# A change to a kernel

A Trainium2 kernel in raw Bass. Each change is traced through the code before it is run; then its result is given, and at the end why.

## The inputs

From the reference program:

~~~python
kernel_name = 'mk_prb_d2_jaxref_r8_9b33fd'
~~~

The reference program's inputs, by name, type and shape:

~~~text
L0_attn_x: float32 [16, 256, 128]
L0_attn_proj_mat: float32 [8, 128]
L0_attn_wq: float32 [128, 128]
L0_attn_bq: float32 [128]
L0_attn_wk: float32 [128, 128]
L0_attn_bk: float32 [128]
L0_attn_wv: float32 [128, 128]
L0_attn_bv: float32 [128]
L0_attn_wo: float32 [128, 128]
L0_attn_bo: float32 [128]
L0_attn_ln1_g: float32 [128]
L0_attn_ln1_b: float32 [128]
L0_attn_w1: float32 [128, 512]
L0_attn_b1: float32 [512]
L0_attn_w2: float32 [512, 128]
L0_attn_b2: float32 [128]
L0_attn_ln2_g: float32 [128]
L0_attn_ln2_b: float32 [128]
L0_ffn_Wqkv: float32 [6, 128, 3072]
L0_ffn_q_scale: float32 [6, 64]
L0_ffn_k_scale: float32 [6, 64]
L0_ffn_Wo: float32 [6, 1024, 128]
L0_ffn_ln_g: float32 [6, 128]
L0_ffn_ln_b: float32 [6, 128]
L0_ffn_W1: float32 [6, 128, 682]
L0_ffn_b1: float32 [6, 682]
L0_ffn_W2: float32 [6, 341, 128]
L0_ffn_b2: float32 [6, 128]
L1_attn_attention_mask: int32 [8, 512]
L1_attn_Wq: float32 [128, 128]
L1_attn_bq: float32 [128]
L1_attn_Wk: float32 [128, 128]
L1_attn_bk: float32 [128]
L1_attn_Wv: float32 [128, 128]
L1_attn_bv: float32 [128]
L1_attn_Wd: float32 [128, 128]
L1_attn_bd: float32 [128]
L1_attn_gamma: float32 [128]
L1_attn_beta: float32 [128]
L1_ffn_W_gate: float32 [128, 8]
L1_ffn_W_in: float32 [8, 128, 512]
L1_ffn_b_in: float32 [8, 512]
L1_ffn_W_out: float32 [8, 512, 128]
L1_ffn_b_out: float32 [8, 128]
~~~

## The kernel

This version passes the check below. Parts that the changes do not touch are left out, as marked.

~~~python
from contextlib import ExitStack
import numpy as np
import concourse.bass as bass
from concourse import mybir
F32 = mybir.dt.float32
F32R = mybir.dt.float32r
BF16 = mybir.dt.bfloat16
I32 = mybir.dt.int32
ALU = mybir.AluOpType
ACT = mybir.ActivationFunctionType
AX = mybir.AxisListType.X
B, N, D = 16, 256, 128
P = 128
DEPTH, HEADS, DH, WIN = 6, 16, 64, 32
INNER = HEADS * DH
# ... lines 16 to 18 left out
NW = N // WIN
QKVW = 3 * INNER
SCL = QKVW
RAWW = QKVW + 4 * DH
# ... lines 23 to 40 left out
        self.live = not isinstance(self.n, int) or 0 <= self.n < NTURN
# ... lines 42 to 45 left out
        self.n, self.live = self.m.n * 4 + self.k, self.m.live
def layers_phase(nc, layer_qk, layer_w, consts, XF):
    ctx = ExitStack()
    with ctx:
# ... lines 50 to 56 left out
        ROT = sb("rotary", [P, 2, 2, 2, DH])
        CS = sb("rotary_scaled", [P, 2, 2, 2, DH])
        XHI = [sb(f"x_shifted_hi{i}", [P, N], F32R) for i in range(2)]
        XLO = [sb(f"x_shifted_lo{i}", [P, N], F32R) for i in range(2)]
# ... lines 61 to 63 left out
        QT = sb("q_t", [P, NC_, N])
# ... lines 65 to 67 left out
        VT = sb("v_tokens", [P, 2, 2, NC_, DH])
        V2 = sb("v_by_window", [P, NW, 2, NC_, DH])
        O = sb("attn_out", [P, 512])
        OT = sb("attn_out_t", [P, NC_, N])
# ... lines 72 to 75 left out
        ZS, ZC, XN = sb("y_shifted", [P, N]), sb("y_centered", [P, N]), sb("y_normed", [P, N])
        DG = sb("rstd_diag", [P, 2, P])
        ZQ = DG
        GG = sb("gate", [P, HCH, N])
        NMX = sb("neg_max", [P, 8], F32R)
        SM, RS = sb("row_sum", [P, 8]), sb("row_rsum", [P, 8])
# ... lines 82 to 89 left out
        TP, S, A, X = ps("ps_qk_t"), ps("ps_scores"), ps("ps_attention"), ps("ps_tail")
        W1B = (PJ[1][:, 0:512], PJ[1][:, 512:1024], X[:])
# ... lines 92 to 100 left out
        wo_half, wo_mm, resid1, zs_built, mean_mm, centered, z_sq, var_mm = (sem(x) for x in (
            "wo_half", "wo_mm", "resid1", "zs_built", "mean_mm", "centered", "z_sq", "var_mm"))
# ... lines 103 to 107 left out
        QK_PIECES = ((0, 0, 0), (0, 1, 1), (1, 0, 0), (1, 1, 1))
# ... lines 109 to 120 left out
        def _(sp):
# ... lines 122 to 133 left out
            def tile0(m):
# ... lines 135 to 138 left out
                for h in range(2):
                    k = DH * h
                    sp.dma_start(V2[k + WIN:k + DH, 0, h], VT[0:WIN, 0, h]).then_inc(v2_in, 16)
                    for w in range(1, 4):
                        sp.dma_start(V2[k:k + DH, w, h], VT[WIN * (w - 1):WIN * (w + 1), 0, h]).then_inc(v2_in, 16)
            def tile1(m):
# ... lines 145 to 148 left out
                for h in range(2):
                    k = DH * h
                    sp.dma_start(V2[k + WIN:k + DH, 4, h], VT[0:WIN, 1, h]).then_inc(v2_in, 16)
                    sp.dma_start(V2[k:k + WIN, 4, h], V2[k + WIN:k + DH, 3, h]).then_inc(v2_in, 16)
                    for w in range(1, 4):
                        sp.dma_start(V2[k:k + DH, 4 + w, h], VT[WIN * (w - 1):WIN * (w + 1), 1, h]).then_inc(v2_in, 16)
# ... lines 155 to 173 left out
        def _(pe):
# ... lines 175 to 230 left out
            def score(g):
                if not g.live:
                    return
                base = TILE0 - WIN if g.t == 0 else HALO
                after(pe, exped, g.n)
                mm(S[:].rearrange("p (c k) -> p c k", k=P), IDR[:], MASKR[:, g.t:g.t + 1, :].broadcast_to([P, 4, P]), start=True, stop=False,
                   skip_group_check=True)
                pe.wait_ge(qt_out, g.n + 1)
                pe.wait_ge(kt_out, g.n * 2 + 2)
                if g.t == 1:
                    pe.wait_ge(halo, g.m.n * 2 + g.half + 1)
                for c in range(4):
                    for w in range(4):
                        q, k = g.t * P + WIN * w, base + WIN * w
                        last = mm(S[WIN * w:WIN * w + WIN, c * P:(c + 1) * P], QT[:, 4 * g.half + c, q:q + WIN],
                                  KD[:, :, 4 * g.half + c, k:k + 2 * WIN], start=False, stop=True, skip_group_check=True)
                last.then_inc(scores, 1)
            def shift(g):
                if g.live:
                    pe.wait_ge(nmax, g.n + 1)
                    mm(S[:].rearrange("p (a e) -> p a e", e=DH), IDR[:], NMX[:].unsqueeze(2).broadcast_to((P, 8, DH)), start=False, stop=True,
                       skip_group_check=True).then_inc(shifted, 1)
            def probs_t(g):
                if g.live:
                    pe.wait_ge(exped, g.n + 1)
                    after(pe, ot_out, g.n)
                    for c in range(4):
                        last = nc.tensor.transpose(A[:, c * P:(c + 1) * P], E[:, g.k % 2, c * P:(c + 1) * P], IDENT[:])
                    last.then_inc(pt_mm, 1)
            def pv(g):
                if not g.live:
                    return
                pe.wait_ge(pt_out, g.n + 1)
                pe.wait_ge(v2_in, g.m.n * V2DMA + (V2TILE0 if g.t == 0 else V2DMA))
                for c in range(4):
                    for w in range(4):
                        o = c * P
                        last = mm(A[WIN * w:WIN * w + WIN, o:o + P], PT[:, o + WIN * w:o + WIN * w + WIN],
                                  V2[:, 4 * g.t + w, :, 4 * g.half + c, :], start=True, stop=True)
                last.then_inc(pv_mm, 1)
            def out_t(g):
                if g.live:
                    pe.wait_ge(o_norm, g.n + 1)
                    for c in range(4):
                        last = nc.tensor.transpose(A[:, c * P:(c + 1) * P], O[:, c * P:(c + 1) * P], IDENT[:])
                    last.then_inc(ot_mm, 1)
            def wo_first(m):
                if m.live:
                    pe.wait_ge(ot_out, m.n * 4 + 4)
                    pe.wait_ge(resid2, m.n + (B - 1))
                    for c in range(4):
                        last = mm(X[:, 0:N], W[:, O_WO + c * P:O_WO + (c + 1) * P], OT[:, c, :], start=(c == 0), stop=False)
                    last.then_inc(wo_half, 1)
            def wo_second(m):
                if m.live:
                    for c in range(4, NC_):
                        last = mm(X[:, 0:N], W[:, O_WO + c * P:O_WO + (c + 1) * P], OT[:, c, :], start=False, stop=(c == NC_ - 1))
                    last.then_inc(wo_mm, 1)
# ... lines 289 to 295 stand in the diff
                    pe.wait_ge(z_sq, m.n + 1)
                    for t in range(2):
                        last = mm(X[:, 2 * t:2 * t + 2], ZQ[:, t, :], MEAN[:, 0:2], start=True, stop=True)
                    last.then_inc(var_mm, 1)
            def rstd_rows(m, projected):
                if m.live:
                    pe.wait_ge(diag, m.n + 1)
                    if projected.live:
                        pe.wait_ge(resid1, projected.n + 1)
                    mm(X[:, 0:N], MEAN[:], DG[:].rearrange("p a b -> p (a b)"), start=True, stop=True).then_inc(bc_mm, 1)
            def hidden(m, j):
                for r in range(2):
                    k = r * HCH + j
                    last = mm(W1B[j][:, r * N:(r + 1) * N], W[:, O_W1 + k * P:O_W1 + (k + 1) * P], XN[:], start=True, stop=True)
                last.then_inc(w1_mm, 1)
            def hidden01(m, front):
                if m.live:
                    pe.wait_ge(affine, m.n + 1)
                    pe.wait_ge(rot, front.n * 8 + 4 if front.live else NTURN * 8)
                    hidden(m, 0)
                    hidden(m, 1)
            def hidden2(m, varied):
                if m.live:
                    if varied.live:
                        pe.wait_ge(arg_ln, varied.n + 1)
                    hidden(m, 2)
            def mix(m):
                if m.live:
                    pe.wait_ge(hid, m.n * HCH + HCH)
                    for j in range(HCH):
                        last = mm(X[:, 0:N], W[:, O_W2 + j * P:O_W2 + (j + 1) * P], GG[:, j, :], start=(j == 0), stop=(j == HCH - 1))
                    last.then_inc(w2_mm, 1)
            def first():
                q0(Batch(0, 0))
            def turn(layer, j):
                now, n1, n2 = Batch(layer, j), Batch(layer, j + 1), Batch(layer, j + 2)
                w, e, h = Batch(layer, j - 1), Batch(layer, j - 2), Batch(layer, j - 3)
                gt, gs, ga = ([Group(layer, j, s - d) for s in range(4)] for d in (1, 2, 3))
                score(gs[0])
                probs_t(ga[0])
                q_t(gt[0])
                if j == B - 1 and more(layer):
                    pe.wait_ge(split, layer * 6 + 10)
                k0(n1)
                shift(gs[0])
                pv(ga[0])
                k_t(gt[0])
                rstd_rows(h, e)
                out_t(ga[0])
                v1(now, n1)
                score(gs[1])
                probs_t(ga[1])
                q_t(gt[1])
                q1(n1)
                mean(e)
                shift(gs[1])
                pv(ga[1])
                k_t(gt[1])
                out_t(ga[1])
                if j == 3 and (not isinstance(layer, int) or layer > 0):
                    pe.wait_ge(w_in, layer * 16 + 16)
                hidden01(h, n1)
                variance(e)
                score(gs[2])
                probs_t(ga[2])
                q_t(gt[2])
                hidden2(h, e)
                shift(gs[2])
                pv(ga[2])
                k_t(gt[2])
                k1(n1, h)
                mix(h)
                out_t(ga[2])
                if j == B - 1 and more(layer):
                    pe.wait_ge(split, layer * 6 + 12)
                v0(n1)
                score(gs[3])
                probs_t(ga[3])
                q_t(gt[3])
                if j == B + 1 and more(layer):
                    pe.wait_ge(wo_in, layer * 16 + 32)
                wo_first(w)
                shift(gs[3])
                pv(ga[3])
                k_t(gt[3])
                if j == B - 2 and more(layer):
                    pe.wait_ge(split, layer * 6 + 8)
                q0(n2)
                out_t(ga[3])
                wo_second(w)
            pe.wait_ge(const_in, 48)
            pe.wait_ge(setup, NSETUP)
            pe.wait_ge(wo_in, 16)
            pe.wait_ge(w_in, 16)
            pe.wait_ge(split, 6)
            turns(pe, first, turn)
        @block.scalar
        def _(act):
            a = nc.scalar.activation
            def high_part(m):
                if m.live:
                    after(act, proj_v, m.n * 2 - 2)
                    act.wait_ge(resid2, m.n + 1)
                    a(XHI[m.p][0:64, :], XF[0:64, m.b, :], ACT.Copy).then_inc(x_hi, 1)
                    a(XHI[m.p][64:P, 1:N], XF[64:P, m.b, 0:N - 1], ACT.Copy).then_inc(x_hi, 1)
            def square(m, i):
                if m.live:
                    act.wait_ge(proj_qk, m.n * 4 + i + 1)
                    after(act, sumsq, m.n * 4 + i)
                    a(SQ[:], PJ[i % 2][:], ACT.Square).then_inc(squared, 1)
# ... lines 406 to 411 left out
            def k_t_out(g):
                if not g.live:
                    return
                base = TILE0 if g.t == 0 else TILE1
                act.wait_ge(tk_mm, g.n + 1)
                after(act, scores, g.n - 3)
                if g.t == 0:
                    after(act, halo, g.m.n * 2 - 1 + g.half)
                for h in range(2):
                    r = slice(DH * h, DH * h + DH)
                    a(KD[r, h, 4 * g.half:4 * g.half + 4, base:base + P], TP[r, :].rearrange("p (c k) -> p c k", k=P),
                      ACT.Copy).then_inc(kt_out, 1)
            def halo_copy(m, half):
                if m.live:
                    act.wait_ge(kt_out, m.n * 8 + 2 * half + 2)
                    after(act, scores, m.n * 4 - 1 + half)
                    a(KD[:, :, 4 * half:4 * half + 4, HALO:HALO + WIN], KD[:, :, 4 * half:4 * half + 4, HALO - WIN:HALO],
                      ACT.Copy).then_inc(halo, 1)
            def exps(g):
                if g.live:
                    act.wait_ge(shifted, g.n + 1)
                    after(act, pt_mm, g.n - 1)
                    after(act, esum, g.n - 1)
                    a(E[:, g.k % 2, :], S[:], ACT.Exp, scale=8.0).then_inc(exped, 1)
            def probs_t_out(g):
                if g.live:
                    act.wait_ge(pt_mm, g.n + 1)
                    after(act, pv_mm, g.n)
                    a(PT[:], A[:], ACT.Copy).then_inc(pt_out, 1)
            def out_t_out(g):
                if g.live:
                    act.wait_ge(ot_mm, g.n + 1)
                    after(act, wo_half if g.half == 0 else wo_mm, g.m.n)
                    a(OT[:, 4 * g.half:4 * g.half + 4, g.t * P:(g.t + 1) * P], A[:].rearrange("p (c k) -> p c k", k=P),
                      ACT.Copy).then_inc(ot_out, 1)
            def values_out(m, t):
                if m.live:
                    act.wait_ge(proj_v, m.n * 2 + t + 1)
                    after(act, v2_in, m.n * V2DMA - V2DMA + V2TILE0 if t == 0 else m.n * V2DMA)
                    a(VT[:, t].rearrange("p h c e -> p (h c e)"), PJ[0][:], ACT.Copy).then_inc(v_out, 1)
            def centered_sq(m):
                if m.live:
                    act.wait_ge(centered, m.n + 1)
                    a(ZQ[:].rearrange("p t k -> p (t k)"), ZC[:], ACT.Square).then_inc(z_sq, 1)
            def scale_bias(m):
                if m.live:
                    act.wait_ge(normed, m.n + 1)
                    a(XN[:], XN[:], ACT.Identity, scale=W[:, O_VEC + V_G:O_VEC + V_G + 1],
                      bias=W[:, O_VEC + V_B:O_VEC + V_B + 1]).then_inc(affine, 1)
            def gate(m, j):
                if m.live:
                    if j == 0:
                        after(act, w2_mm, m.n)
                    act.wait_ge(w1_mm, m.n * HCH + j + 1)
                    a(GG[:, j, :], W1B[j][:, N:2 * N], ACT.Gelu,
                      bias=W[:, O_VEC + V_B1 + HCH + j:O_VEC + V_B1 + HCH + j + 1]).then_inc(gated, 1)
            def first():
                act.sem_inc(resid2, B)
                high_part(Batch(0, 0))
                square(Batch(0, 0), 0)
            def turn(layer, j):
                now, n1, n2 = Batch(layer, j), Batch(layer, j + 1), Batch(layer, j + 2)
                e, h = Batch(layer, j - 2), Batch(layer, j - 3)
                gt, gs, ga = ([Group(layer, j, s - d) for s in range(4)] for d in (1, 2, 3))
# ... lines 476 to 483 stand in the diff
                    act.wait_ge(w_in, layer * 16 + 16)
                scale_bias(h)
# ... lines 486 to 494 stand in the diff
                probs_t_out(ga[2])
# ... lines 496 to 502 stand in the diff
                out_t_out(ga[2])
                values_out(n1, 0)
                probs_t_out(ga[3])
                q_t_out(gt[3])
                exps(gs[3])
                halo_copy(now, 1)
                k_t_out(gt[3])
                square(n2, 0)
                out_t_out(ga[3])
            act.wait_ge(setup, NSETUP)
            act.wait_ge(w_in, 16)
            turns(act, first, turn)
        @block.gpsimd
        def _(pool):
            tt = nc.gpsimd.tensor_tensor
            def low_part(m, before):
                if not m.live:
                    return
                pool.wait_ge(x_hi, m.n * 2 + 2)
                after(pool, proj_v, m.n * 2 - 2)
                after(pool, before[0], before[1])
                tt(XLO[m.p][0:64, :], XF[0:64, m.b, :], XHI[m.p][0:64, :].bitcast(F32), ALU.subtract).then_inc(x_lo, 1)
                tt(XLO[m.p][64:P, 1:N], XF[64:P, m.b, 0:N - 1], XHI[m.p][64:P, 1:N].bitcast(F32), ALU.subtract).then_inc(x_lo, 1)
                pool.wait_ge(x_lo, m.n * 2 + 2)
            def add_terms(m, i):
                if m.live:
                    u = U[m.p][:, i // 2, i % 2, :]
                    pool.wait_ge(rot, m.n * 8 + 2 * i + 2)
                    tt(u, u, TB[:], ALU.add).then_inc(added, 1)
            def scale(m, k):
                if not m.live:
                    return
                t, half = k // 2, k % 2
                pool.wait_ge(added, m.n * 4 + 2 * t + 2)
                pool.wait_ge(rn, m.n + 1)
                u = U[m.p][:, t, :, 512 * half:512 * half + 512].rearrange("p x (h e) -> p x h e", e=DH)
                r = RN[m.p][:, 0:64].rearrange("p (j h) -> p j h", h=HEADS)[:, 2 * t:2 * t + 2, 8 * half:8 * half + 8]
                tt(u, u, r.unsqueeze(3).broadcast_to((P, 2, 8, DH)), ALU.mult).then_inc(scaled, 1)
            def first():
                low_part(Batch(0, 0), (setup, 0))
            def turn(layer, j):
                now, n1, n2 = Batch(layer, j), Batch(layer, j + 1), Batch(layer, j + 2)
                scale(now, 0)
                add_terms(n1, 0)
                scale(now, 1)
                add_terms(n1, 1)
                scale(now, 2)
                add_terms(n1, 2)
                low_part(n2, (added, n1.n * 4 + 3))
                scale(now, 3)
                add_terms(n1, 3)
            nc.gpsimd.memset(V2[:], 0.0).then_inc(setup, 1)
            nc.gpsimd.memset(KD[:], 0.0).then_inc(setup, 1)
            pool.wait_ge(setup, NSETUP)
            turns(pool, first, turn)
        @block.vector
        def _(dve):
            tt, stt, ts, cp = nc.vector.tensor_tensor, nc.vector.scalar_tensor_tensor, nc.vector.tensor_scalar, nc.vector.tensor_copy
            dve.wait_ge(const_in, 48)
            cp(MASKR[:].rearrange("p a b -> p (a b)"), TB[:, 0:2 * P]).then_inc(setup, 1)
            cp(IDR[:], IDENT[:]).then_inc(setup, 1)
            nc.vector.memset(MEAN[:], 1.0 / D).then_inc(setup, 1)
            nc.vector.memset(ZS[:], 0.0).then_inc(setup, 1)
            nc.vector.memset(ARG[:], 1.0).then_inc(setup, 1)
            nc.vector.memset(TINY[:], 1e-24).then_inc(setup, 1)
            dve.wait_ge(setup, 8)
            for i in range(2):
                cp(XHI[i][64:P, 0:1], ZS[64:P, 0:1]).then_inc(setup, 1)
                cp(XLO[i][64:P, 0:1], ZS[64:P, 0:1]).then_inc(setup, 1)
            dve.wait_ge(setup, NSETUP)
            def divide(layer, x, sem, used):
                o = slice(x * INNER, (x + 1) * INNER)
                dve.wait_ge(raw_in, layer * 16 + 16)
                after(dve, sem, used)
                cp(HI[:, o], RAW[:, o]).then_inc(split, 1)
                dve.wait_ge(split, layer * 6 + 2 * x + 1)
                tt(LO[:, o], RAW[:, o], HI[:, o].bitcast(F32), ALU.subtract).then_inc(split, 1)
            def tables(layer):
                dve.wait_ge(raw_in, layer * 16 + 16)
                scl = RAW[:, SCL:SCL + 4 * DH].rearrange("p (u x) -> p u x", u=1).broadcast_to([P, 2, 4 * DH])
                tt(CS[:].rearrange("p t a b e -> p t (a b e)"), ROT[:].rearrange("p t a b e -> p t (a b e)"), scl, ALU.mult).then_inc(cs_built, 1)
                dve.wait_ge(cs_built, layer + 1)
# ... lines 585 to 600 stand in the diff
                if m.live:
                    dve.wait_ge(squared, m.n * 4 + i + 1)
                    if i == 0:
                        after(dve, arg_qk, m.n)
                    nc.vector.reduce_sum(SS[:, 16 * i:16 * i + 16], SQ[:].rearrange("p (h e) -> p h e", e=DH), AX).then_inc(sumsq, 1)
            def row_max(g):
                if g.live:
                    dve.wait_ge(scores, g.n + 1)
                    nc.vector.tensor_reduce(NMX[:], S[:].rearrange("p (a e) -> p a e", e=DH), AX, ALU.max, negate=True).then_inc(nmax, 1)
            def row_sum(g):
                if g.live:
                    dve.wait_ge(exped, g.n + 1)
                    nc.vector.reduce_sum(SM[:], E[:, g.k % 2, :].rearrange("p (a e) -> p a e", e=DH), AX).then_inc(esum, 1)
                    dve.wait_ge(esum, g.n + 1)
                    nc.vector.reciprocal(RS[:], SM[:]).then_inc(rsum, 1)
            def norm_out(g):
                if g.live:
                    dve.wait_ge(pv_mm, g.n + 1)
                    after(dve, ot_mm, g.n)
                    dve.wait_ge(rsum, g.n + 1)
                    tt(O[:].rearrange("p (a e) -> p a e", e=DH), A[:].rearrange("p (a e) -> p a e", e=DH),
                       RS[:].unsqueeze(2).broadcast_to((P, 8, DH)), ALU.mult).then_inc(o_norm, 1)
            def variance_arg(m):
                if m.live:
                    dve.wait_ge(var_mm, m.n + 1)
                    ts(ARG[:, 64:66], X[:, 0:4].rearrange("p (t u) -> p t u", u=2)[:, :, 0], 1e-5, 1.0 / (D * D), ALU.add, ALU.mult).then_inc(arg_ln, 1)
            def newton(m, e):
                if not m.live and not e.live:
                    return
                if m.live:
                    dve.wait_ge(sumsq, m.n * 4 + 4)
                    tt(ARG[:, 0:64], SS[:], TINY[:, 0:1].broadcast_to((P, 64)), ALU.max).then_inc(arg_qk, 1)
                if e.live:
                    dve.wait_ge(arg_ln, e.n + 1)
                if m.live:
                    dve.wait_ge(arg_qk, m.n + 1)
                yi = YR[:].bitcast(I32)
                for k in range(CH):
                    if k > 0:
                        dve.wait_ge(chain, m.n * CH + k)
                    if k == 0:
                        ins = ts(yi, ARG[:].bitcast(I32), 1, None, ALU.arith_shift_right)
                    elif k == 1:
                        ins = ts(yi, yi, -1.0, RSQRT_SEED, ALU.mult, ALU.add)
                    elif k % 3 == 2:
                        ins = tt(RT[:], YR[:], YR[:], ALU.mult)
                    elif k % 3 == 0:
                        ins = stt(RT[:], RT[:], -0.5, ARG[:], ALU.mult, ALU.mult)
                    elif k < CH - 1:
                        ins = stt(YR[:], RT[:], 1.5, YR[:], ALU.add, ALU.mult)
                    else:
                        after(dve, scaled, m.n * 4 - 4 if m.live else (m.n - 1) * 4 if m.n <= NTURN + 1 else NTURN * 4)
                        ins = stt(RN[m.p][:], RT[:], 1.5, YR[:], ALU.add, ALU.mult).then_inc(rn, 1)
                    if k < CH - 1:
                        ins.then_inc(chain, 1)
                    else:
                        dve.sem_inc(chain, 1)
            def rstd_diag(m, turned):
                if m.live:
                    dve.wait_ge(rn, turned.n + 1)
                    after(dve, bc_mm, m.n)
                    tt(DG[:], IDENT[:].unsqueeze(1).broadcast_to((P, 2, P)), RN[turned.p][:, 64:66].unsqueeze(2).broadcast_to((P, 2, P)),
                       ALU.mult).then_inc(diag, 1)
# ... lines 664 to 678 stand in the diff
                    dve.wait_ge(bc_mm, m.n + 1)
                    dve.wait_ge(centered, m.n + 1)
                    tt(XN[:], ZC[:], X[:, 0:N], ALU.mult).then_inc(normed, 1)
            def glu(m, j):
                if m.live:
                    dve.wait_ge(gated, m.n * HCH + j + 1)
                    stt(GG[:, j, :], W1B[j][:, 0:N], W[:, O_VEC + V_B1 + j:O_VEC + V_B1 + j + 1], GG[:, j, :],
                        ALU.add, ALU.mult).then_inc(hid, 1)
            def finish(m):
                if m.live:
                    dve.wait_ge(w2_mm, m.n + 1)
                    stt(XF[:, m.b, :], X[:, 0:N], W[:, O_VEC + V_B2:O_VEC + V_B2 + 1], XF[:, m.b, :], ALU.add, ALU.add).then_inc(resid2, 1)
# ... lines 691 to 728 stand in the diff
                newton(n1, e)
                rstd_diag(e, n1)
            tables(0)
            for x in range(3):
                divide(0, x, proj_v, 0)
            turns(dve, lambda: None, turn)
BLK = 512
NBLK = B * N // BLK
RH, RD, RM = 16, 8, 128
ROUND = 12582912.0
TWO_PI = 6.2831850
CHAIN = 11
NORM_STEPS = 15
A_WQ, A_WK, A_WV, A_WO, A_W1, A_W2 = 0, 128, 256, 384, 512, 1024
A_BV, A_VEC = 1536, 1664
(AV_BQ, AV_BK, AV_BO, AV_G1, AV_B1, AV_G2, AV_B2, AV_BH, AV_BOUT) = (0, 1, 2, 3, 4, 5, 6, 7, 11)
AW = A_VEC + 12
def layer_norm(nc, S, tag):
    class LN:
        pass
    ln = LN()
    mean, cent, sq, var, arg, chain, out = (S(f"{tag}_{x}") for x in ("mean", "cent", "sq", "var", "arg", "chain", "out"))
    ln.out, ln.cent = out, cent
    tt, stt, ts = nc.vector.tensor_tensor, nc.vector.scalar_tensor_tensor, nc.vector.tensor_scalar
    def pe_mean(eng, q, src, M, bank):
        nc.tensor.matmul(bank, M[:], src, start=True, stop=True).then_inc(mean, 1)
    def pe_var(eng, q, M, ZQ, bank):
        eng.wait_ge(sq, q + 1)
        nc.tensor.matmul(bank, M[:], ZQ[:], start=True, stop=True).then_inc(var, 1)
    def act(eng, q, ZC, ZQ):
        eng.wait_ge(cent, q + 1)
        nc.scalar.activation(ZQ[:], ZC[:], ACT.Square).then_inc(sq, 1)
    def dve(eng, q, a, b, src, ZC, X2, YR, RT, bank, eps, dst, g=None, bias=None):
        yi = YR[:].bitcast(I32)
        for k in range(a, b):
            if k == 0:
                eng.wait_ge(mean, q + 1)
                tt(ZC[:], src, bank, ALU.subtract).then_inc(cent, 1)
            elif k == 1:
                eng.wait_ge(var, q + 1)
                ts(X2[:], bank, eps, None, ALU.add).then_inc(arg, 1)
            elif k < 13:
                if k == 2:
                    eng.wait_ge(arg, q + 1)
                else:
                    eng.wait_ge(chain, q * CHAIN + k - 2)
                if k == 2:
                    ins = ts(yi, X2[:].bitcast(I32), 1, None, ALU.arith_shift_right)
                elif k == 3:
                    ins = ts(yi, yi, -1.0, RSQRT_SEED, ALU.mult, ALU.add)
                elif k % 3 == 1:
                    ins = tt(RT[:], YR[:], YR[:], ALU.mult)
                elif k % 3 == 2:
                    ins = stt(RT[:], RT[:], -0.5, X2[:], ALU.mult, ALU.mult)
                else:
                    ins = stt(YR[:], RT[:], 1.5, YR[:], ALU.add, ALU.mult)
                ins.then_inc(chain, 1)
            elif k == 13:
                eng.wait_ge(chain, q * CHAIN + CHAIN)
                tt(dst, ZC[:], YR[:], ALU.mult).then_inc(out, 2 if g is None else 1)
            elif g is not None:
                eng.wait_ge(out, 2 * q + 1)
                ts(dst, dst, g, bias, ALU.mult, ALU.add).then_inc(out, 1)
    ln.pe_mean, ln.pe_var, ln.act, ln.dve = pe_mean, pe_var, act, dve
    return ln
def features_phase(nc, xT, attn_w, consts, XF, x_attn):
    ctx = ExitStack()
    with ctx:
# ... lines 797 to 806 left out
        X = sb("x", [P, BLK])
# ... lines 808 to 848 left out
        def _(sp):
# ... lines 850 to 852 left out
            sp.dma_start(X[:], xT[:, 0, :]).then_inc(x_in, 16)
            sp.dma_start(XQ[:], xT[:, 0, :]).then_inc(xq_in, 16)
            sp.wait_ge(ln.cent, 1)
            sp.dma_start(X[:], xT[:, 1, :]).then_inc(x_in, 16)
            sp.sem_inc(y_free, 1)
            with sp.Fori(1, NBLK - 1) as i:
                sp.wait_ge(ln.cent, 2 * i + 1)
                sp.dma_start(X[:], xT[:, i + 1, :]).then_inc(x_in, 16)
# ... lines 861 to 874 left out
        def _(pe):
            mm = nc.tensor.matmul
            def norm_part(p, t):
                if t == 18:
                    pe.wait_ge(x_in, 16 * p + 16)
                    ln.pe_mean(pe, 2 * p, X[:], MEAN, NORMB)
                if t == 20:
                    ln.pe_var(pe, 2 * p, MEAN, ZQ, NORMB)
                if t == 25:
                    pe.wait_ge(ln.out, 4 * p + 2)
                    ln.pe_mean(pe, 2 * p + 1, XF2(XF, p), MEAN, NORMB)
# ... lines 886 to 914 left out
            def turn(i, has_tail, has_next):
# ... lines 916 to 923 left out
                def use(t):
# ... lines 925 to 932 left out
                    else:
                        j, g = (t - 16) // 4, (t - 16) % 4
                        for s in range(2):
                            for r in range(2):
                                last = mm(AB[32 * g:32 * g + 32, s * N:(s + 1) * N], KVP[:, s, 2 * j + r, 32 * g:32 * g + 32],
                                          FT[:, t % 2, r, s * N:(s + 1) * N], start=(j == 0 and s == 0 and r == 0), stop=True,
# ... lines 939 to 1035 left out
        def _(dve):
            tt, stt, ts, cp = nc.vector.tensor_tensor, nc.vector.scalar_tensor_tensor, nc.vector.tensor_scalar, nc.vector.tensor_copy
# ... lines 1038 to 1041 left out
            ts(PBF[:], PB[:], float(1.0 / (np.sqrt(RD) * 2 * np.pi)), None, ALU.mult).then_inc(setup, 2)
# ... lines 1043 to 1048 left out
            def norm_part(p, t):
                if t in FIRST:
                    if t == 19:
                        dve.wait_ge(x_in, 16 * p + 16)
                    ln.dve(dve, 2 * p, *FIRST[t], X[:], ZC, X2, YR, RT, NORMB, 1e-5, XF2(XF, p))
                if t in SECOND:
                    if t == 26:
                        dve.wait_ge(ln.out, 4 * p + 2)
                    ln.dve(dve, 2 * p + 1, *SECOND[t], XF2(XF, p), ZC, X2, YR, RT, NORMB, 1e-5, X2N[:], vec(AV_G1), vec(AV_B1))
            def tail_part(q, t):
                if t == 2:
                    dve.wait_ge(wo_done, q + 1)
                    dve.wait_ge(y_free, q + 1)
                    stt(Y[:], G[:], vec(AV_BO), XF2(XF, q), ALU.add, ALU.add).then_inc(y_done, 1)
# ... lines 1063 to 1066 left out
                if t == 19:
                    dve.wait_ge(w2_mm, q + 1)
                    stt(Y[:], G[:], vec(AV_BOUT), Y[:], ALU.add, ALU.add).then_inc(xo, 1)
                if t == 20:
                    dve.wait_ge(xo, 2 * q + 1)
                    dve.wait_ge(xq_in, 16 * q + 16)
                    tt(Y[:], Y[:], XQ[:], ALU.add).then_inc(xo, 1)
# ... lines 1074 to 1079 left out
            def turn(i, has_tail, has_next):
                dve.wait_ge(proj, 3 * i + 3)
                for c in range(4):
                    out = bass_diag(VP, c)
                    tt(out, G[:, c * P:(c + 1) * P].rearrange("p (g j d) -> p j g d", g=4, j=4),
                       W[:, A_BV:A_BV + P].rearrange("p (g j d) -> p j g d", g=4, j=4), ALU.add).then_inc(vpad, 1)
                for t in range(NTILE):
# ... lines 1087 to 1091 left out
                    ts(RA[:, b, :].bitcast(I32), RR[:, b, :].bitcast(I32), 0x7FFFFFFF, None, ALU.bitwise_and).then_inc(fabs, 1)
# ... lines 1093 to 1097 left out
def XF2(XF, i):
    return XF[:].rearrange("p (i s) t -> p i (s t)", s=2)[:, i, :]
# ... lines 1100 to 1110 left out
def experts_phase(nc, x_attn, attn_w, gate_w, w_in, b_in, w_out, b_out, consts, XF, out):
    ctx = ExitStack()
    with ctx:
# ... lines 1114 to 1129 left out
        XN = sb("x_normed", [P, BLK])
# ... lines 1131 to 1201 left out
        def _(pe):
# ... lines 1203 to 1205 left out
            def attention(i, t):
# ... lines 1207 to 1231 left out
                if t == 17:
                    pe.wait_ge(kv_heads, i + 1)
                    for s in range(2):
                        mm(NUM[:, s * N:(s + 1) * N], NUMW[:, s, :], Q[:, s * N:(s + 1) * N], start=True, stop=True)
                        last = mm(DEN[:, s * N:(s + 1) * N], DENW[:, s, :], Q[:, s * N:(s + 1) * N], start=True, stop=True)
# ... lines 1237 to 1321 left out
        def _(dve):
            tt, stt, ts, cp = nc.vector.tensor_tensor, nc.vector.scalar_tensor_tensor, nc.vector.tensor_scalar, nc.vector.tensor_copy
# ... lines 1324 to 1333 left out
            def row(o):
                return W[:, o:o + P].rearrange("p (u d) -> p u d", u=1).broadcast_to([P, NT, P])
# ... lines 1336 to 1340 left out
            def attention(i, t):
# ... lines 1342 to 1348 left out
                if t == 0:
                    dve.wait_ge(x_in, 16 * i + 16)
                    tt(X1[:], XA[:], XF2(XF, i), ALU.add).then_inc(x1_done, 1)
# ... lines 1352 to 1359 left out
                if t == 10:
                    dve.wait_ge(q_mm, i + 1)
                    ts(QM[:], G[:], vec(CV_BQ), 0.0, ALU.add, ALU.min).then_inc(q_min, 1)
                    step(ts(Q[:], G[:], vec(CV_BQ), 0.0, ALU.add, ALU.max))
                    dve.wait_ge(k_mm, i + 1)
                    step(tt(tokens(KR), tokens(KB), row(C_BK), ALU.add))
                if t == 11:
                    chained()
                    ts(KM[:], KR[:], 0.0, None, ALU.min).then_inc(k_min, 1)
                    dve.wait_ge(gate_mm, i + 1)
                    step(cp(GL[:].rearrange("p c e -> p (c e)"), KV[:, 384:384 + NT * E_]))
                if t == 12:
                    chained()
                    dve.wait_ge(v_mm, i + 1)
                    step(tt(VE[:, :, 0:P], tokens(VB), row(C_BV), ALU.add))
# ... lines 1375 to 1377 left out
                    tt(GD[:].rearrange("p (c u) -> p c u", u=1), TOPV[:, :, 1:2], TOPV[:, :, 0:1], ALU.subtract).then_inc(gate_diff, 1)
                    for c in range(NT):
                        step(nc.vector.max_index(out=TOPI[:, c, :], in_max=TOPV[:, c, :], in_values=GL[:, c, :]))
                if t == 14:
                    dve.wait_ge(q_exp, i + 1)
                    tt(Q[:], Q[:], QE[:], ALU.add).then_inc(q_done, 1)
                    dve.wait_ge(k_exp, i + 1)
                    dve.wait_ge(q_done, i + 1)
                    stt(KE[:], KR[:], 0.0, KM[:], ALU.max, ALU.add).then_inc(kv_in, 1)
                    chained()
                    step(cp(TOPF[:], TOPI[:]))
                if t == 16:
                    dve.wait_ge(kv_mm, i + 1)
                    step(ts(KS[:], KV[:, 0:2 * VW].rearrange("p (s w) -> p s w", s=2)[:, :, P], 1e-6, None, ALU.add))
                    for s in range(2):
                        step(tt(NUMW[:, s, :], KV[:, s * VW:s * VW + P], HEADMASK[:], ALU.mult))
                    chained()
                    step(ts(DENW[:, 0, :], HEADMASK[:], KS[:, 0:1], None, ALU.mult))
                    step(ts(DENW[:, 1, :], HEADMASK[:], KS[:, 1:2], None, ALU.mult))
# ... lines 1397 to 1399 left out
                    step(ts(GW[:, 0, :], GE[:], 1.0, None, ALU.add))
# ... lines 1401 to 1403 left out
                    step(tt(GW[:, 1, :], GW[:, 0, :], GE[:], ALU.mult))
                if t == 17:
                    chained()
                    for c in range(NT):
                        step(ts(CA[:, c, :], IOTA[:], TOPF[:, c, 0:1], GW[:, 0, c:c + 1], ALU.is_equal, ALU.mult))
                        step(ts(CB[:, c, :], IOTA[:], TOPF[:, c, 1:2], GW[:, 1, c:c + 1], ALU.is_equal, ALU.mult))
                    chained()
                    tt(CA[:], CA[:], CB[:], ALU.add).then_inc(comb, 1)
                if t == 18:
# ... lines 1413 to 1416 left out
                    tt(CTX[:], NUM[:], RD_[:], ALU.mult).then_inc(ctx_done, 1)
                if t == 20:
                    dve.wait_ge(wd_mm, i + 1)
                    stt(HS[:], G[:], vec(CV_BD), XN[:], ALU.add, ALU.add).then_inc(res, 1)
# ... lines 1421 to 1431 left out
                if t == 30:
                    dve.wait_ge(ln.out, 4 * i + 4)
                    tt(AT[:], AT[:], X1[:], ALU.add).then_inc(r_done, 1)
                    assert k[0] == CSTEPS, k[0]
            def turn(i, has_next):
                after(dve, y_acc, SLOTS * i)
                dve.wait_ge(x_hi, i + 1)
                tt(XLO[:], XN[:], XHI[:].bitcast(F32), ALU.subtract).then_inc(x_lo, 1)
# ... lines 1440 to 1445 left out
                def add(e, c):
# ... lines 1447 to 1450 left out
                    stt(Y[:, c, :], YB[e % 2][:, c * P:(c + 1) * P], CE[:, c, e:e + 1], Y[:, c, :], ALU.mult, ALU.add).then_inc(y_acc, 1)
                for t in range(SLOTS):
                    e, m = t // HM, t % HM
                    if e > 1:
                        add(e - 2, m)
                    if has_next:
                        attention(i + 1, t)
                for e in (E_ - 2, E_ - 1):
                    for c in range(NT):
                        add(e, c)
                dve.wait_ge(y_acc, SLOTS * (i + 1))
            def split_w_in():
# ... lines 1463 to 1465 left out
                tt(WILO[:], WI[:], WIHI[:].bitcast(F32), ALU.subtract).then_inc(wi_split, 1)
            blocks(dve, attention, turn, split_w_in)
HD1 = D // HEADS
def constant_tables():
    half = np.arange(0, DH, 2, dtype=np.float32)
    inv_freq = (np.float32(1) / np.power(np.float32(10000), half / np.float32(DH))).astype(np.float32)
    t = np.arange(N, dtype=np.float32)
    freqs = np.tile(t[:, None] * inv_freq[None, :], (1, 2))
    base = ((half + np.float32(0.4 * DH)) / np.float32(1.4 * DH)).astype(np.float32)
    scale = np.tile(np.power(base[None, :], ((t - N // 2) / np.float32(WIN // 2))[:, None]).astype(np.float32), (1, 2))
    cos, sin = np.cos(freqs).astype(np.float32), np.sin(freqs).astype(np.float32)
    sign = np.where(np.arange(DH) < DH // 2, -1, 1).astype(np.float32)
    rotary = np.zeros((N, 2, 2, DH), np.float32)
    for s, k in enumerate((scale, (np.float32(1) / scale).astype(np.float32))):
        rotary[:, s, 0] = cos * k
        rotary[:, s, 1] = sin * sign * k
    rotary = rotary.reshape(2, P, 4 * DH).transpose(1, 0, 2).reshape(P, 8 * DH)
# ... lines 1483 to 1488 left out
    return dict(rotary=rotary, mask=np.repeat(window_mask[:, :, None], 2, 2).reshape(P, 4 * DH), ident=np.eye(P, dtype=np.float32),
                head_mask=np.kron(np.eye(HEADS), np.ones((HD1, HD1))).astype(np.float32),
                iota=np.tile(np.arange(E_, dtype=np.float32), (P, 1)))
def swap_halves(a):
    return a.reshape(*a.shape[:-1], -1, 2, DH // 2)[..., ::-1, :].reshape(a.shape)
def layers_layout(Wqkv, q_scale, k_scale, Wo, ln_g, ln_b, W1, b1, W2, b2):
# ... lines 1495 to 1498 left out
    qkv[:DEPTH, :, 2 * INNER:SCL] = v.reshape(DEPTH, P, NC_, 2, DH).transpose(0, 1, 3, 2, 4).reshape(DEPTH, P, INNER)
    for i, w in enumerate((q_scale, swap_halves(q_scale), k_scale, swap_halves(k_scale))):
        qkv[:DEPTH, :, SCL + i * DH:SCL + (i + 1) * DH] = w[:, None, :]
# ... lines 1502 to 1534 left out
def projection_layout(proj):
    out = np.zeros((P, 4, 4, RM), np.float32)
    for h in range(HEADS):
        out[HD1 * h:HD1 * (h + 1), h % 4, h // 4] = proj
    return out.reshape(P, HEADS * RM)
def kernel(**inputs):
# ... lines 1541 to 1559 left out
    out = nc.dram_tensor("out_0_dram", (B, N, D), F32, kind="ExternalOutput").ap()
# ... lines 1561 to 1563 left out
def build(nc, aps, out):
    x_attn = nc.dram_tensor("x_attn", (P, NBLK, BLK), F32, kind="Internal").ap()
    out_tokens = out.rearrange("b t d -> (b t) d").rearrange("(i c p) d -> p i c d", c=NT, p=P)
    with nc.sbuf_tensor("stream", [P, B, N], F32) as XF:
        features_phase(nc, aps["x"], aps["features_w"], aps, XF, x_attn)
        layers_phase(nc, aps["layer_qk"], aps["layer_w"], aps, XF)
        experts_phase(nc, x_attn, aps["mixing_w"], aps["gate_w"], aps["expert_in"], aps["expert_b_in"],
                      aps["expert_out"], aps["expert_b_out"], aps, XF, out_tokens)
~~~

## The check

Each version is built for the chip and then run in the instruction-level simulator with its race detector on. The run must end, and the outputs must be finite and agree with the reference within bounds. A version can fail by a data race, a semaphore race, a deadlock, NaN or inf, wrong values, a read of memory that it has not written, or a refusal by the build. The simulator fills memory that was never written with NaN and refuses most reads of bytes that still belong to an earlier tile. The race detector takes semaphore waits and drains, with what follows from them, as order. Queue order serves between TensorE's matmuls and transposes, except in the row-tile case below; on another engine it does not order a compute instruction's write after an earlier compute instruction's read, whatever the distance. It also counts as data races, when nothing orders them, two engines on one PSUM bank and 32-partition quadrant, reads included; two matmuls from different row tiles of one tiling mode into one bank and quadrant; and two Pool instructions in which different Q7 cores both read or both write the same 16 partitions, the cores being counted from each operand's start partition. A wait on an engine's compute instruction covers its earlier compute instructions. Most reads of SBUF or PSUM bytes last written under another tensor's name are refused, padding included.

## Change 1, to the kernel above

~~~diff
--- before.py
+++ after.py
@@ -289,7 +289,7 @@
             def mean(m):
                 if m.live:
                     after(pe, normed, m.n)
-                    pe.wait_ge(zs_built, m.n * 3 + 3)
+                    pe.wait_ge(zs_built, m.n * 2 + 2)
                     mm(X[:, 0:N], MEAN[:], ZS[:], start=True, stop=True).then_inc(mean_mm, 1)
             def variance(m):
                 if m.live:
@@ -476,8 +476,8 @@
                 probs_t_out(ga[0])
                 q_t_out(gt[0])
                 exps(gs[0])
+                k_t_out(gt[0])
                 square(n1, 1)
-                k_t_out(gt[0])
                 out_t_out(ga[0])
                 values_out(now, 1)
                 if j == 3 and (not isinstance(layer, int) or layer > 0):
@@ -486,9 +486,10 @@
                 probs_t_out(ga[1])
                 q_t_out(gt[1])
                 exps(gs[1])
-                square(n1, 2)
                 centered_sq(e)
                 k_t_out(gt[1])
+                high_part(n2)
+                square(n1, 2)
                 out_t_out(ga[1])
                 gate(h, 0)
                 gate(h, 1)
@@ -496,7 +497,6 @@
                 q_t_out(gt[2])
                 gate(h, 2)
                 exps(gs[2])
-                high_part(n2)
                 k_t_out(gt[2])
                 halo_copy(now, 0)
                 square(n1, 3)
@@ -585,16 +585,20 @@
             def swapped(b):
                 a = PJ[b][:, DH // 2:DH // 2 + 1]
                 return bass.AP(tensor=a.tensor, offset=a.offset, ap=[list(a.ap[0]), [DH, HEADS], [-(DH // 2), 2], [1, DH // 2]])
-            def rotate(m, i):
+            def cosines(m, i):
                 if not m.live:
                     return
                 t, x, b = QK_PIECES[i]
                 dve.wait_ge(squared, m.n * 4 + i + 1)
                 after(dve, tk_mm if x else tq_mm, m.n * 4 - 6 + 2 * t)
                 cos = CS[:, t, x, 0, :].unsqueeze(1).broadcast_to((P, HEADS, DH))
-                sin = CS[:, t, x, 1, :].rearrange("p (a b) -> p a b", a=2).unsqueeze(1).broadcast_to((P, HEADS, 2, DH // 2))
                 tt(U[m.p][:, t, x, :].rearrange("p (h e) -> p h e", e=DH), PJ[b][:].rearrange("p (h e) -> p h e", e=DH), cos,
                    ALU.mult).then_inc(rot, 1)
+            def sines(m, i):
+                if not m.live:
+                    return
+                t, x, b = QK_PIECES[i]
+                sin = CS[:, t, x, 1, :].rearrange("p (a b) -> p a b", a=2).unsqueeze(1).broadcast_to((P, HEADS, 2, DH // 2))
                 after(dve, added, m.n * 4 + i)
                 tt(TB[:].rearrange("p (h a b) -> p h a b", a=2, b=DH // 2), swapped(b), sin, ALU.mult).then_inc(rot, 1)
             def sum_squares(m, i):
@@ -664,15 +668,13 @@
             def add_residual(m):
                 if m.live:
                     dve.wait_ge(wo_mm, m.n + 1)
+                    tt(ZS[0:64, :], XF[0:64, m.b, :], X[0:64, 0:N], ALU.add).then_inc(zs_built, 1)
+                    tt(ZS[64:P, 1:N], XF[64:P, m.b, 0:N - 1], X[64:P, 0:N - 1], ALU.add).then_inc(zs_built, 1)
                     tt(XF[:, m.b, :], XF[:, m.b, :], X[:, 0:N], ALU.add).then_inc(resid1, 1)
-                    dve.wait_ge(resid1, m.n + 1)
-                    ts(ZS[0:64, :], XF[0:64, m.b, :], 0.0, None, ALU.add).then_inc(zs_built, 1)
-                    ts(ZS[64:P, 1:N], XF[64:P, m.b, 0:N - 1], 0.0, None, ALU.add).then_inc(zs_built, 1)
-                    nc.vector.memset(ZS[64:P, 0:1], 0.0).then_inc(zs_built, 1)
             def center(m):
                 if m.live:
                     dve.wait_ge(mean_mm, m.n + 1)
-                    dve.wait_ge(zs_built, m.n * 3 + 3)
+                    dve.wait_ge(zs_built, m.n * 2 + 2)
                     tt(ZC[:], ZS[:], X[:, 0:N], ALU.subtract).then_inc(centered, 1)
             def normalize(m):
                 if m.live:
@@ -691,38 +693,42 @@
             def turn(layer, j):
                 n1, w, e, h = Batch(layer, j + 1), Batch(layer, j - 1), Batch(layer, j - 2), Batch(layer, j - 3)
                 gs, ga = ([Group(layer, j, s - d) for s in range(4)] for d in (2, 3))
+                cosines(n1, 0)
                 row_max(gs[0])
+                row_sum(ga[0])
+                sines(n1, 0)
+                norm_out(ga[0])
                 add_residual(e)
-                row_sum(ga[0])
                 sum_squares(n1, 0)
-                rotate(n1, 0)
-                norm_out(ga[0])
                 normalize(h)
+                cosines(n1, 1)
                 row_max(gs[1])
                 row_sum(ga[1])
+                sines(n1, 1)
                 center(e)
+                norm_out(ga[1])
                 sum_squares(n1, 1)
-                rotate(n1, 1)
-                norm_out(ga[1])
                 variance_arg(e)
                 if j == B - 1 and more(layer):
                     divide(layer + 1, 2, proj_v, layer * B * 2 + 2 * B)
                 if j == B - 2 and more(layer):
                     divide(layer + 1, 0, proj_qk, layer * B * 4 + 4 * B - 1)
+                cosines(n1, 2)
                 row_max(gs[2])
                 glu(h, 0)
                 glu(h, 1)
                 row_sum(ga[2])
+                sines(n1, 2)
+                norm_out(ga[2])
+                glu(h, 2)
                 sum_squares(n1, 2)
-                glu(h, 2)
-                rotate(n1, 2)
-                norm_out(ga[2])
+                cosines(n1, 3)
                 row_max(gs[3])
                 finish(h)
                 row_sum(ga[3])
+                sines(n1, 3)
+                norm_out(ga[3])
                 sum_squares(n1, 3)
-                rotate(n1, 3)
-                norm_out(ga[3])
                 if j == B - 2 and more(layer):
                     divide(layer + 1, 1, proj_qk, layer * B * 4 + 4 * B)
                     tables(layer + 1)
~~~

### Trace

1. The diff, in order.
 - `mean`: the `zs_built` wait goes from `m.n * 3 + 3` to `m.n * 2 + 2`.
 - ACT turn: `k_t_out(gt[0])` moves before `square(n1, 1)`; `high_part(n2)` and `square(n1, 2)` come after `k_t_out(gt[1])`. This touches SQ, PJ, XHI, XF, and `squared`, `x_hi`, `kt_out`.
 - `rotate` becomes `cosines` (writes U) and `sines` (writes TB), both on `rot`.
 - `add_residual`: ZS is now formed from XF and X before XF is updated. The `resid1` wait and the ZS memset go, and `zs_built` rises by 2 per batch.
 - `center`: the same new count.
 - DVE turn: cosines, sines, `norm_out`, `sum_squares`, `glu(h, 2)` are reordered.

2. Do the counts of `zs_built` agree? Batch 0 raises it to 2 and both waiters ask for 0*2+2 = 2. Batch 7 ends at 16 and they ask 16. The last of the 96 batches, n = 95, ends at 192 and they ask 192. Every increment is on a DVE instruction. The counts match.

3. Who writes `ZS[64:P, 0:1]` now? Setup has `nc.vector.memset(ZS[:], 0.0)`, and the new writes cover rows 0:64 and columns 1:N of rows 64:P. Column 0 of the upper rows therefore keeps its zero under the same name. Values: the old code copied XF + X out of XF; the new one adds the same two terms, and the shifted slice pairs `XF[..., 0:N - 1]` with `X[64:P, 0:N - 1]`. The sums are equal.

4. Are the new operands legal? Each ZS `tt` has one SBUF and one PSUM input, fp32, on VectorE. The Trainium skill's PSUM page permits one PSUM tensor input. All starts are at partition 0 or 64. Legal.

5. Can the ZS write of batch m overtake readers of batch m-1? The readers are the mean matmul and `center(m-1)`. `add_residual(m)` waits `wo_mm` at m+1. PE issues `wo_second(m)` at the end of turn m+1, and in that same turn `variance(m-1)` waited `z_sq`. That square waited `centered` at m, the increment of `center(m-1)`. The mean matmul is also behind `centered` through `mean_mm`. This one is ordered by the chain `centered` → `z_sq` → `wo_mm`.

6. What orders the XF update after the reads in `add_residual`? The DVE stream for batch 0 is:
 - `dve.wait_ge(wo_mm, 1)`
 - `tt(ZS[0:64, :], XF[0:64, 0, :], X[0:64, 0:N], ...)`, a read of XF rows 0:64
 - `tt(ZS[64:P, 1:N], XF[64:P, 0, 0:N - 1], ...)`, a read of XF rows 64:P
 - `tt(XF[:, 0, :], XF[:, 0, :], X[:, 0:N], ...)`, a write of all rows.
No wait or drain stands among the last three. The check states that queue order on an engine other than TensorE does not order a write after an earlier read. The old code did not have this pair: XF was written first, then `dve.wait_ge(resid1, m.n + 1)` preceded the ZS reads. Batches 1, 7 and 95 run the same lines. Write-after-read on the same XF bytes stands unordered in every batch.

7. Does the removed `resid1` wait open a PSUM conflict too? PE `mean(e)` writes `X[:, 0:N]` after waiting `zs_built`, which now counts only the two ZS instructions; the XF `tt` that reads X comes later and raises `resid1`. In steady state `rstd_rows(h, e)` earlier in the PE turn waits `resid1` for e. At layer 0, j = 2, e is batch 0 and h is batch -1, not live, so `rstd_rows` does nothing. Then `mean(0)` waits `zs_built` at 2 and `after(pe, normed, 0)`. Neither covers the third `tt`. Formerly the ZS increments followed the `resid1` wait and did cover it. The bodies of `v1` and `q1` are left out, but the first `resid1` at risk is one that the printed waits do not ask for. This is a second exposure: PE writing and VectorE reading one bank and quadrant.

8. Does `rot` keep its meaning? Per piece the order is still cosines then sines, pieces 0 to 3: counts 8n+1 to 8n+8. `add_terms` waits 8n+2i+2, the sines of piece i. `sines` has `after(dve, added, m.n * 4 + i)` for the TB reuse. Its PJ read follows the `squared` wait that its cosines made. PJ's next writer needs the rot count, printed for `hidden01` as `front.n * 8 + 4`, which is sines 1. Unchanged in effect.

9. Can the new order deadlock? In a middle turn, DVE `cosines(n1, 1)` needs `square(n1, 1)`, which follows `k_t_out(gt[0])` on ACT; that needs PE `k_t(gt[0])`, behind `shift(gs[0])`, which needs `row_max(gs[0])`, already issued on DVE. `cosines(n1, 2)` needs `square(n1, 2)`, behind `k_t_out(gt[1])`, which needs `row_max(gs[1])`: earlier too. `variance_arg(e)` needs `variance(e)`, behind `hidden01`, which asks rot 8n+4, supplied by `sines(n1, 1)` before it. `cosines(n1, 3)` needs `square(n1, 3)`, behind `k_t_out(gt[2])`, fed by `row_max(gs[2])`; `glu(h, 2)` follows `gate(h, 2)`, issued before `exps(gs[2])`. No cycle shows in the printed lines.

10. Does the earlier `high_part(n2)` overwrite a used XHI? It keeps `after(act, proj_v, m.n * 2 - 2)`, all V projections through `now`, the prior user of that parity. `values_out(now, 1)` has already waited for that count on ACT, so it adds no stall. Its XF read waits `resid2` at n2.n+1. Both hazards are held by waits in the function itself.

11. Do the small DVE buffers stay ordered? The RS write in `row_sum(g)` waits `esum` at g.n+1, a DVE instruction after `norm_out(g-1)`, so that read is covered. O is guarded by `after(dve, ot_mm, g.n)`. SS keeps its `arg_qk` guard. Closed.

12. Forecast: counts, values and progress hold. The XF write directly behind two reads of the same bytes on VectorE, with no wait, arises on every schedule from batch 0; the X bank conflict at j = 2 is a further possible one. Both are of one class, and the detector should report a data race first.

Verdict before the run: it fails with a data race (chance of passing: 4 in 100).

### Result

The version failed with a data race.

~~~text
RaceCondition: Single-core race (core 0)
WRITE(stream) without proper synchronization with prior op READ(stream) which is DVE instruction #1041, but this WRITE is only synchronized with DVE instructions through #1038.
Prior Instruction I-21681 : DVE TensorTensor wait:S[wo_mm]>=1 out=[dt.float32@y_shifted_set:[[256, 64], [1, 256]]] in=[dt.float32@stream_set:[[4096, 64], [1, 256]], dt.float32@ps_tail_set:[[512, 64], [1, 256]]] op=AluOpType.add  update:S[zs_built]++1
Current Instruction I-21683 : DVE TensorTensor out=[dt.float32@stream_set:[[4096, 128], [1, 256]]] in=[dt.float32@stream_set:[[4096, 128], [1, 256]], dt.float32@ps_tail_set:[[512, 128], [1, 256]]] op=AluOpType.add  update:S[resid1]++1
~~~

## Trying a fix

Step 6 found this: DVE #1041 (I-21681) reads stream, and I-21683 writes it while synchronized only through #1038. A `zs_built` wait must precede the XF update. Step 7's neighbouring slip also needs mending: `mean` must wait `resid1`, covering the third read of X.

~~~diff
--- before.py
+++ after.py
@@ -291,4 +291,5 @@
                     after(pe, normed, m.n)
                     pe.wait_ge(zs_built, m.n * 2 + 2)
+                    pe.wait_ge(resid1, m.n + 1)
                     mm(X[:, 0:N], MEAN[:], ZS[:], start=True, stop=True).then_inc(mean_mm, 1)
             def variance(m):
@@ -671,4 +672,5 @@
                     tt(ZS[0:64, :], XF[0:64, m.b, :], X[0:64, 0:N], ALU.add).then_inc(zs_built, 1)
                     tt(ZS[64:P, 1:N], XF[64:P, m.b, 0:N - 1], X[64:P, 0:N - 1], ALU.add).then_inc(zs_built, 1)
+                    dve.wait_ge(zs_built, m.n * 2 + 2)
                     tt(XF[:, m.b, :], XF[:, m.b, :], X[:, 0:N], ALU.add).then_inc(resid1, 1)
             def center(m):
~~~

The DVE wait covers both ZS instructions before XF is overwritten, and the PE wait covers the last read of X before the mean matmul. Counts are 2 and 1 per batch, all supplied earlier in the same DVE turn, so neither wait closes a cycle. The remaining risk is a hidden fault in the reordered turns, whose projection bodies are left out; the printed waits seem to hold there. Chance of passing: 88 in 100.

The patched version passed the check.

The check found no race, deadlock or wrong value; the run was not made on a chip. The `zs_built` wait cures the `XF` fault and keeps the change. "Step 7's neighbouring slip also needs mending" is false, and the `resid1` wait in `mean` is redundant. At j = 2, `sum_squares(n1, 0)` follows `add_residual(e)` on VectorE, and `square(n1, 1)` waits for its `sumsq`. `out_t_out(ga[0])` follows that square on ScalarE, and `probs_t(ga[1])`, which PE issues before `mean(e)`, waits for its `ot_out`. So the last read of X already lies before the mean matmul. In steady state `rstd_rows` waits for `resid1` as well.

## Why change 1 failed

The deciding rule is the check's own: on an engine other than TensorE, queue order does not order a write after an earlier read. Before the change XF was written first, and the `resid1` wait held the ZS reads behind it.

Whether a chip would be harmed is not settled. The Trainium skill's VectorE page says that the DRAIN does not make a same-engine read-after-write safe; the unordered pair here is a write after a read.

The trace in hindsight. Step 6 decided it, at batch 0. Step 7 is false where it calls the X pair "a second exposure", and step 12 repeats this as a possible conflict at j = 2. Step 7 looked only for waits on `resid1` and `zs_built`, and missed the printed chain `sumsq` → `ot_out`, by which `mean(0)` comes after the third `tt`.

The pass also supports steps 2, 8 and 9 on counts and progress, as far as the simulator reaches, since the patch leaves the changed turn order and the counts as they were.

To carry over. When a change moves an update behind reads of the same bytes on one engine other than TensorE, check that a wait or drain that covers the reads stands before the write. The wait may be on the readers' own semaphore or on anything that follows from their completion. A wait that ordered the reads after the write says nothing about the reverse order.
